# A change to a kernel

A Trainium2 kernel in raw Bass. Each change is traced through the code before it is run; then its result is given, and at the end why.

## The reference

~~~python
import numpy as np
import jax
import jax.numpy as jnp
def _softmax(x, axis=-1):
    return jax.nn.softmax(x, axis=axis)
def _gelu(x):
    return jax.nn.gelu(x, approximate=True)
def _silu(x):
    return jax.nn.silu(x)
def _sigmoid(x):
    return jax.nn.sigmoid(x)
def _layernorm(x, axis=-1, eps=1e-05):
    m = jnp.mean(x, axis=axis, keepdims=True)
    v = jnp.var(x, axis=axis, keepdims=True)
    return (x - m) / jnp.sqrt(v + eps)
def _scatter_add(tgt, idx, src, axis=0):
    return tgt.at[idx].add(src)
def _segment_sum(src, seg, n):
    return jax.ops.segment_sum(src, seg, n)
kernel_name = 'mk_flamingo_gated_d1_seqx_r4_4c2f77'
def setup_inputs(seed: int=0):
    np.random.seed(seed)
    _w = jnp.asarray
    def _rec_inputs():
        import jax
        import jax.numpy as jnp
        _rk = jax.random.key(seed)
        x = -0.0002928 + 1 * jax.random.normal(jax.random.fold_in(_rk, 1), (4, 1024, 256), jnp.float32)
        _lenS = 1024 - jax.random.randint(jax.random.fold_in(_rk, 7), (4,), 0, max(1, 1024 // 4) + 1, jnp.int32)
        _lenS2 = 64 - jax.random.randint(jax.random.fold_in(_rk, 8), (4,), 0, max(1, 64 // 4) + 1, jnp.int32)
        _ctx_1024P = jax.random.normal(jax.random.fold_in(_rk, 11), (4, 16, 256), jnp.float32)
        _ctx_1024c = jax.random.dirichlet(jax.random.fold_in(_rk, 511), 0.3 * jnp.ones((16,), jnp.float32), (4, 64))
        _ctx_1024t = jnp.einsum('bsk,bkd->bsd', _ctx_1024c, _ctx_1024P)
        _ctx_1024t = _ctx_1024t * jax.lax.rsqrt(jnp.mean(jnp.square(_ctx_1024t)) + 1e-12) * 0.953939
        ctx_1024 = -1.39393e-06 + 0.999914 * (_ctx_1024t + 0.3 * jax.random.normal(jax.random.fold_in(_rk, 611), (4, 64, 256), jnp.float32))
        _validS = jnp.arange(1024)[None, :] < _lenS[:, None]
        _validS2 = jnp.arange(64)[None, :] < _lenS2[:, None]
        _causal = jnp.tril(jnp.ones((1024, 1024), dtype=bool))
        mask_BxSxS2_if1 = jnp.where(jnp.ones((4, 1024, 64), dtype=bool), 1, 0).astype(jnp.int32)
        _g = jax.random.normal(jax.random.fold_in(_rk, 9001), (2, 1), jnp.float32)
        _g = jnp.sign(_g) * jnp.maximum(jnp.abs(_g), 1.0) + (_g == 0) * 1.0
        g_xattn = _g[0]
        g_ffn = _g[1]
        return (x, ctx_1024, mask_BxSxS2_if1, g_xattn, g_ffn)
    x, ctx_1024, mask_BxSxS2_if1, g_xattn, g_ffn = _rec_inputs()
    def _L0_xattn_setup():
        import jax, jax.numpy as jnp
        import numpy as np
        HIDDEN = 256
        HEADS = 16
        D_K = HIDDEN // HEADS
        B, S = (2, 512)
        def _split_heads(x):
            b, s, _ = x.shape
            return x.reshape(b, s, HEADS, D_K).transpose(0, 2, 1, 3)
        key = jax.random.key(seed)
        ks = jax.random.split(key, 12)
        sc = 1.0 / np.sqrt(HIDDEN)
        return {'q': jax.random.normal(ks[0], (B, S, HIDDEN), jnp.float32), 'k': jax.random.normal(ks[1], (B, S, HIDDEN), jnp.float32), 'v': jax.random.normal(ks[2], (B, S, HIDDEN), jnp.float32), 'mask': jnp.ones((B, S, S), jnp.int32), 'Wq': jax.random.normal(ks[3], (HIDDEN, HIDDEN), jnp.float32) * sc, 'bq': jnp.zeros((HIDDEN,), jnp.float32), 'Wk': jax.random.normal(ks[4], (HIDDEN, HIDDEN), jnp.float32) * sc, 'bk': jnp.zeros((HIDDEN,), jnp.float32), 'Wv': jax.random.normal(ks[5], (HIDDEN, HIDDEN), jnp.float32) * sc, 'bv': jnp.zeros((HIDDEN,), jnp.float32), 'Wo': jax.random.normal(ks[6], (HIDDEN, HIDDEN), jnp.float32) * sc, 'bo': jnp.zeros((HIDDEN,), jnp.float32)}
    _L0_xattn_all = _L0_xattn_setup()
    _L0_xattn_in = {k: v for k, v in _L0_xattn_all.items() if k in ('Wq', 'bq', 'Wk', 'bk', 'Wv', 'bv', 'Wo', 'bo')}
    del _L0_xattn_all
    def _L0_ffn_setup():
        import jax, jax.numpy as jnp
        import numpy as np
        B, S, H, FFN, E = (2, 512, 256, 1024, 8)
        key = jax.random.key(seed)
        k0, k1, k2, k3 = jax.random.split(key, 4)
        return {'hidden_states': jax.random.normal(k0, (B, S, H), dtype=jnp.float32), 'Wr': jax.random.normal(k1, (H, E), dtype=jnp.float32) * 0.02, 'br': jnp.zeros((E,), dtype=jnp.float32), 'W1': jax.random.normal(k2, (E, H, FFN), dtype=jnp.float32) * 0.02, 'W2': jax.random.normal(k3, (E, FFN, H), dtype=jnp.float32) * 0.02}
    _L0_ffn_all = _L0_ffn_setup()
    _L0_ffn_in = {k: v for k, v in _L0_ffn_all.items() if k in ('Wr', 'br', 'W1', 'W2')}
    del _L0_ffn_all
    return {'x': x, 'ctx_1024': ctx_1024, 'mask_BxSxS2_if1': mask_BxSxS2_if1, 'g_xattn': g_xattn, 'g_ffn': g_ffn, 'L0_xattn_Wq': _L0_xattn_in['Wq'], 'L0_xattn_bq': _L0_xattn_in['bq'], 'L0_xattn_Wk': _L0_xattn_in['Wk'], 'L0_xattn_bk': _L0_xattn_in['bk'], 'L0_xattn_Wv': _L0_xattn_in['Wv'], 'L0_xattn_bv': _L0_xattn_in['bv'], 'L0_xattn_Wo': _L0_xattn_in['Wo'], 'L0_xattn_bo': _L0_xattn_in['bo'], 'L0_ffn_Wr': _L0_ffn_in['Wr'], 'L0_ffn_br': _L0_ffn_in['br'], 'L0_ffn_W1': _L0_ffn_in['W1'], 'L0_ffn_W2': _L0_ffn_in['W2']}
def reference(x, ctx_1024, mask_BxSxS2_if1, g_xattn, g_ffn, L0_xattn_Wq, L0_xattn_bq, L0_xattn_Wk, L0_xattn_bk, L0_xattn_Wv, L0_xattn_bv, L0_xattn_Wo, L0_xattn_bo, L0_ffn_Wr, L0_ffn_br, L0_ffn_W1, L0_ffn_W2):
    import jax
    import jax.numpy as jnp
    def _L0_xattn_ref(q, k, v, mask, Wq, bq, Wk, bk, Wv, bv, Wo, bo):
        import jax, jax.numpy as jnp
        import numpy as np
        HIDDEN = 256
        HEADS = 16
        D_K = HIDDEN // HEADS
        B, S = (2, 512)
        def _split_heads(x):
            b, s, _ = x.shape
            return x.reshape(b, s, HEADS, D_K).transpose(0, 2, 1, 3)
        qh = _split_heads(q @ Wq.T + bq)
        kh = _split_heads(k @ Wk.T + bk)
        vh = _split_heads(v @ Wv.T + bv)
        scores = jnp.einsum('bhqd,bhkd->bhqk', qh, kh) / np.sqrt(D_K).astype(np.float32)
        scores = jnp.where(mask[:, None, :, :] == 0, jnp.float32(-1000000000.0), scores)
        probs = jax.nn.softmax(scores, axis=-1)
        ctx = jnp.einsum('bhqk,bhkd->bhqd', probs, vh)
        concat = ctx.transpose(0, 2, 1, 3).reshape(q.shape[0], -1, HIDDEN)
        return concat @ Wo.T + bo
    def _L0_ffn_ref(hidden_states, Wr, br, W1, W2):
        import jax, jax.numpy as jnp
        import numpy as np
        B, S, H, FFN, E = (2, 512, 256, 1024, 8)
        b, s, h = hidden_states.shape
        x = hidden_states.reshape(-1, h)
        route = jax.nn.sigmoid(x @ Wr + br)
        max_prob = jnp.max(route, axis=1, keepdims=True)
        max_ind = jnp.argmax(route, axis=1)
        out = jnp.zeros_like(x)
        n_experts = Wr.shape[1]
        for e in range(n_experts):
            mask = (max_ind == e)[:, None].astype(x.dtype)
            y = jax.nn.gelu(x @ W1[e], approximate=False) @ W2[e]
            out = out + mask * y
        out = out * max_prob
        return out.reshape(b, s, h)
    x = x + jnp.tanh(g_xattn[0]) * _L0_xattn_ref(_layernorm(x, axis=-1), ctx_1024, ctx_1024, mask_BxSxS2_if1, L0_xattn_Wq, L0_xattn_bq, L0_xattn_Wk, L0_xattn_bk, L0_xattn_Wv, L0_xattn_bv, L0_xattn_Wo, L0_xattn_bo)
    x = x + jnp.tanh(g_ffn[0]) * _L0_ffn_ref(_layernorm(x, axis=-1), L0_ffn_Wr, L0_ffn_br, L0_ffn_W1, L0_ffn_W2)
    return x
_drawn_inputs = setup_inputs
def setup_inputs(seed=0):
    import zlib
    import numpy as np
    out = dict(_drawn_inputs(seed))
    spreads = {'L0_xattn_bq': (0.0, 0.366),
     'L0_xattn_bk': (0.0, 0.8),
     'L0_xattn_bv': (0.0, 0.1),
     'L0_xattn_bo': (0.0, 0.1),
     'L0_ffn_br': (0.0, 0.1)}
    factors = {}
    for name, (base, spread) in spreads.items():
        noise = np.random.default_rng([zlib.crc32(name.encode()), seed]).standard_normal(out[name].shape)
        drawn = base * np.exp(spread * noise) if base else spread * noise
        out[name] = jnp.asarray(drawn.astype(out[name].dtype))
    for name, factor in factors.items():
        out[name] = (out[name] * factor).astype(out[name].dtype)
    return out
~~~

## The kernel

This version passes the check below. Parts that the changes do not touch are left out, as marked.

~~~python
import concourse.bass as bass
from concourse import mybir
from contextlib import ExitStack
B, S, H = 4, 1024, 256
SK = 64
NH, DK = 16, 16
E, F = 8, 1024
P = 128
HC = H // P
BLK, T = 512, 4
NBLK = B * S // BLK
NPAIR = NH // 2
BIG = float(2.0 ** 100)
TT = 256
# ... lines 15 to 19 left out
C_MEAN, C_RSTD, C_COEF, C_ID, ROW = H, H + 1, H + 2, H + 3, H + 4
# ... lines 21 to 26 left out
def wait(eng, sem, value, passed=None):
    if not isinstance(value, int) or value > 0:
        eng.wait_ge(sem, value)
        if passed is not None and not isinstance(value, int):
            eng.sem_inc(passed, 1)
# ... lines 32 to 55 left out
class Chain:
    def __init__(self, eng, sem, per):
        self.eng, self.sem, self.per = eng, sem, per
    def begin(self, k):
        self.base, self.n = self.per * k, 0
    def add(self, ins):
        self.n += 1
        return ins.then_inc(self.sem, 1)
    def sync(self):
        self.eng.wait_ge(self.sem, self.base + self.n)
    def link(self, ins):
        self.add(ins)
        self.sync()
    def end(self):
        assert self.n == self.per, (self.n, self.per)
def build(nc, x, ctxT, mask, maskT, g_xattn, g_ffn, WqT, bq, WkT, bk, WvT, bv, WoT, bo, Wr, br, W1, W2, out):
    f32, f32r, bf16, i32 = mybir.dt.float32, mybir.dt.float32r, mybir.dt.bfloat16, mybir.dt.int32
    ALU, ACT, AX = mybir.AluOpType, mybir.ActivationFunctionType, mybir.AxisListType
# ... lines 74 to 81 left out
    with ctx:
        def sem(name):
# ... lines 84 to 86 left out
        bank = {n: ctx.enter_context(nc.psum_tensor(n, [P, 512], f32))
                for n in ("X0", "X1", "S0", "S1", "T0", "T1", "O0", "O1")}
        X, SC, TS, O = ([bank[f"{n}{i}"] for i in range(2)] for n in "XSTO")
# ... lines 90 to 104 left out
        base = sb("base", [P, E], f32, A)
        tokid = sb("tokid", [P, T], f32, A)
        tokid_i = sb("tokid_i", [P, T], i32, A)
        prio = sb("prio", [P, E], f32, A)
# ... lines 109 to 111 left out
        tgt = sb("tgt", [P, 2], f32, A)
        bq_c = sb("bq_c", [P, HC], f32, A)
# ... lines 114 to 119 left out
        wo_h = sb("wo_h", [P, HC, H], f32r, A)
        wo_l = sb("wo_l", [P, HC, H], f32r, A)
# ... lines 122 to 132 left out
        xt = [sb(f"xt{i}", [P, T, H], f32, A) for i in range(2)]
# ... lines 134 to 137 left out
        st = sb("st", [P, T, 6], f32, A)
        mv = sb("mv", [P, T, 2], f32, A)
# ... lines 140 to 145 left out
        q_h = [sb(f"q_h{i}", [P, HC, BLK], f32r, A) for i in range(2)]
        q_l = [sb(f"q_l{i}", [P, HC, BLK], f32r, A) for i in range(2)]
# ... lines 148 to 155 left out
        c_h = sb("c_h", [P, HC, BLK], f32r, A)
        c_l = sb("c_l", [P, HC, BLK], f32r, A)
        pay = [sb(f"pay{i}", [P, T, ROW], f32, A) for i in range(2)]
# ... lines 159 to 164 left out
        e1 = sb("e1", [P, T, E], f32, A)
        pr = sb("pr", [P, T, E], f32, A)
        pm = sb("pm", [P, T], f32, A)
        eq = sb("eq", [P, T, E], f32, A)
        w_ = sb("w_", [P, T, E], f32, A)
        wm = sb("wm", [P, T], f32, A)
        onehot = sb("onehot", [P, T + 1, E], bf16, A)
        rk = sb("rk", [P, T, E], f32, A)
        rsel = sb("rsel", [P, T, E], f32, A)
        slot_f = sb("slot_f", [P, T], f32, A)
        slot = [sb(f"slot{i}", [P, T], i32, A) for i in range(2)]
# ... lines 176 to 190 left out
        s = {n: sem(n) for n in (
# ... lines 192 to 208 left out
        scat = [s["scat0"], s["scat1"]]
# ... lines 210 to 224 left out
        with nc.Block() as blk:
            @blk.sync
            def _(sp):
# ... lines 228 to 234 left out
                def load_x(n):
                    wait(sp, s["xn_ready"], T * (n.k - 1), s["sp_passed"])
                    sp.dma_start(xt[n.h][:], x_v[n.k]).then_inc(x_in[n.h], 16)
# ... lines 238 to 242 left out
                def load_rows(b):
                    if isinstance(b.k, int) and b.k < 2:
                        sp.wait_ge(s["setup_dve"], SETUP_DVE)
                    wait(sp, scat[b.h], 16 + 16 * T * b.m, s["sp_passed"])
                    sp.dma_start(pay[b.h][:, :, 0:H], x_v[b.k]).then_inc(rows_in[b.h], 16)
# ... lines 248 to 271 left out
                for e in range(E):
                    r = sp.value_load(padrow[0:1, e:e + 1], min_val=0, max_val=E * CAP - TT)
                    sp.dma_start(bins[bass.ds(r, TT), :].rearrange("(n p) c -> p n c", p=P),
                                 padding[:].unsqueeze(1).broadcast_to([P, TT // P, ROW])).then_inc(s["pads_done"], 16)
# ... lines 276 to 278 left out
            def _(pool):
# ... lines 280 to 284 left out
                def sync():
                    pool.wait_ge(s["pool_const"], n)
# ... lines 287 to 302 left out
                done(pool.affine_select(out=identf[:], in_=identf[:], compare_op=ALU.not_equal, fill=1.0,
                                        base=0, pattern=[[-1, P]], channel_multiplier=1))
                done(pool.affine_select(out=before_bf[:], in_=before_bf[:], compare_op=ALU.is_gt, fill=0.0,
                                        base=0, pattern=[[1, P]], channel_multiplier=-1))
                done(pool.affine_select(out=headmask[:], in_=headmask[:], compare_op=ALU.is_ge, fill=0.0,
                                        base=0, pattern=[[-DK, NH // 2]], channel_multiplier=1))
                done(pool.affine_select(out=sel_f[0:SK], in_=sel_f[0:SK], compare_op=ALU.not_equal, fill=1.0,
                                        base=0, pattern=[[0, NPAIR], [0, 2], [-1, SK]], channel_multiplier=1))
# ... lines 311 to 315 left out
                done(pool.affine_select(out=tri[:], in_=tri[:], compare_op=ALU.is_ge, fill=0.0,
                                        base=0, pattern=[[1, E], [-1, E]], channel_multiplier=0))
                sync()
                done(pool.affine_select(out=headmask[:], in_=headmask[:], compare_op=ALU.is_ge, fill=0.0,
                                        base=DK - 1, pattern=[[DK, NH // 2]], channel_multiplier=-1))
# ... lines 321 to 323 left out
                def spare_rows():
                    half = SPARE // 2
                    for h in range(2):
                        pool.dma_start(
                            bins[E * CAP + h * half:E * CAP + (h + 1) * half, :].rearrange("(n p) c -> p n c", p=P),
                            padding[:].unsqueeze(1).broadcast_to([P, half // P, ROW])).then_inc(scat[h], 16)
# ... lines 330 to 338 left out
                def bias_rows(b):
                    wait(pool, rows_in[b.h], 16 * (b.m + 1), s["pool_passed"])
                    pool.tensor_tensor(pay[b.h][:, :, 0:H], pay[b.h][:, :, 0:H],
                                       bo_b[:].unsqueeze(1).broadcast_to([P, T, H]),
                                       ALU.add).then_inc(s["xb_done"], 1)
                def rstd(b, moments, eps_out, result, ready, done_, steps):
                    wait(pool, ready, T * (b.k + 1), s["pool_passed"])
                    pool.tensor_scalar(eps_out[:], moments[:, :, 1], EPS, None, ALU.add).then_inc(steps, 1)
                    wait(pool, steps, b.k + 1, s["pool_passed"])
                    pool.tensor_tensor(result, eps_out[:], half_exp[:], ALU.pow).then_inc(done_, 1)
                def norm1_scales(n):
                    wait(pool, s["stat_ready"], T * (n.k + 1), s["pool_passed"])
                    wait(pool, s["x_centred"], T * n.k, s["pool_passed"])
                    pool.tensor_scalar(nm[:], mv[:, :, 0], -1.0, None, ALU.mult).then_inc(s["negated"], 1)
# ... lines 353 to 363 left out
                def scatter(b):
                    wait(pool, s["slot_ready"], b.k + 1, s["pool_passed"])
                    wait(pool, s["pay_ready"], 2 * (b.k + 1), s["pool_passed"])
                    wait(pool, s["rstd2_ready"], b.k + 1, s["pool_passed"])
                    for t in range(T):
                        pool.indirect_dma_start(
                            out=bins, out_offset=bass.IndirectOffsetOnAxis(ap=slot[b.h][:, t:t + 1], axis=0),
                            in_=pay[b.h][:, t, :], in_offset=None).then_inc(scat[b.h], 16)
# ... lines 372 to 383 left out
                def batch_keys(a):
                    if isinstance(a.k, int) and a.k == 0:
                        pool.wait_ge(s["setup_dve"], SETUP_DVE)
                        keys(a.m)
                        for m in range(1, B):
                            for ch in range(HC):
                                pool.tensor_tensor(
                                    kbd[:, m, ch, :].rearrange("p (h k) -> p h k", k=SK),
                                    kT_h[:, ch, m, :].bitcast(f32).unsqueeze(1).broadcast_to([P, NH // 2, SK]),
                                    headmask[:].unsqueeze(2).broadcast_to([P, NH // 2, SK]), ALU.mult)\
# ... lines 394 to 423 left out
                for h in range(2):
                    wait(pool, scat[h], 16 + 16 * T * NBLK // 2, s["pool_passed"])
            @blk.scalar
            def _(act):
# ... lines 428 to 430 left out
                act.activation(tgt[:], tg[:], ACT.Tanh).then_inc(s["setup_act"], 1)
                def norm1(n):
                    act.wait_ge(s["negated"], n.k + 1)
                    wait(act, s["xT_done"], HC * n.k)
                    for t in range(T):
                        act.activation(xn[:, t, :], xt[n.h][:, t, :], ACT.Identity, bias=nm[:, t:t + 1])\
# ... lines 437 to 442 left out
                def xn_hi(a, c):
                    act.wait_ge(s["xT_done"], HC * a.k + c + 1)
                    wait(act, s["q_done"], HC * a.k)
                    act.copy(xnT_h[:, c, :], X[c][:]).then_inc(s["xnT_hi"], 1)
                def q_hi(a):
                    for c in range(HC):
                        act.wait_ge(s["q_done"], HC * a.k + c + 1)
                        wait(act, s["tsc_done"], NPAIR * (a.k - 1))
                        act.activation(q_h[a.h][:, c, :], X[c][:], ACT.Identity, bias=bq_c[:, c:c + 1])\
                           .then_inc(s["q_hi"], 1)
                def maxima(a):
                    act.wait_ge(s["mxT_done"], a.k + 1)
                    act.copy(mx[a.h][SK:SK + NH, :], SC[0][0:NH, :]).then_inc(s["mx_ready"], 1)
                def exps(b, g):
                    if isinstance(b.k, int) and b.k == 0 and g == 0:
# ... lines 458 to 468 left out
                def sums(b, g):
                    act.wait_ge(s["pv_done"], NPAIR * b.k + 2 * g + 2)
                    v, r = 64 * (g % 2), 64 - 64 * (g % 2)
                    if g % 2 == 0:
                        wait(act, s["ctx_done"], 2 * (b.k - 1) + g // 2 + 1)
                        wait(act, (s["ctx_lo0"], s["ctx_lo1"])[g // 2], b.k)
                    act.copy(den[v:v + 64, g // 2, :], O[g % 2][r:r + 64, :]).then_inc(s["den_ready"], 1)
                    act.copy(cn[v:v + 64, g // 2, :], O[g % 2][v:v + 64, :]).then_inc(s["den_ready"], 1)
                def ctx_high(b):
                    act.wait_ge(s["ctx_done"], 2 * b.k + 1)
                    wait(act, s["wo_done"], T * b.k)
                    act.copy(c_h[:, 0, :], cn[:, 0, :]).then_inc(s["ctx_hi"], 1)
                def xn2_copy(c):
                    for i in range(HC):
                        act.wait_ge(s["x2T_done"], HC * c.k + i + 1)
                        act.copy(xn2T[:, i, :], X[i][:]).then_inc(s["xn2T_ready"], 1)
                def route_exp(c):
                    act.wait_ge(s["lg_done"], c.k + 1)
                    wait(act, s["ezT_done"], c.k)
                    act.activation(ez[:], X[1][0:E, :], ACT.Exp, bias=nbr_c[:, 0:1], scale=-1.0)\
                       .then_inc(s["ez_ready"], 1)
                def step(n, a, b, c, d):
# ... lines 491 to 497 left out
                    if a is not None:
                        q_hi(a)
# ... lines 500 to 521 left out
            def _(dve):
                su = Chain(dve, s["setup_dve"], SETUP_DVE)
                su.begin(0)
                su.add(dve.memset(vbd_h[:].bitcast(f32), 0.0))
                su.add(dve.memset(vbd_l[:].bitcast(f32), 0.0))
                def key_setup():
                    dve.wait_ge(s["keys_in"], 16 * (HC + 2))
                    for c in range(HC):
                        dve.wait_ge(s["setup_pe"], c + 1)
                        su.add(dve.tensor_scalar(kT[:, c], X[c][:, 0:B * SK].rearrange("p (b k) -> p b k", b=B),
                                                 bk_c[:, c:c + 1], DK ** -0.5, ALU.add, ALU.mult))
                    assert su.n == KEYS_DVE
                    su.sync()
                    su.link(dve.tensor_copy(kT_h[:], kT[:]))
                    su.add(dve.tensor_tensor(kT_l[:], kT[:], kT_h[:].bitcast(f32), ALU.subtract))
                    dve.wait_ge(s["pool_const"], POOL_CONST)
                    for c in range(HC):
                        su.add(dve.tensor_tensor(
                            kbd[:, 0, c, :].rearrange("p (h k) -> p h k", k=SK),
                            kT_h[:, c, 0, :].bitcast(f32).unsqueeze(1).broadcast_to([P, NH // 2, SK]),
                            headmask[:].unsqueeze(2).broadcast_to([P, NH // 2, SK]), ALU.mult))
                    dve.wait_ge(s["wq_in"], 32)
                    su.link(dve.tensor_copy(wq_h[:], wq_t))
                    su.add(dve.tensor_tensor(wq_l[:], wq_t, wq_h[:].bitcast(f32), ALU.subtract))
                    assert su.n == QUERIES_DVE
                def late_setup():
                    dve.wait_ge(s["wv_in"], 32)
                    for n in range(2):
                        dve.wait_ge(s["setup_pe"], 3 + n)
                        su.link(dve.tensor_tensor(vf[n], SC[n][:].rearrange("p (b c) -> p b c", b=2),
                                                  bv_b.unsqueeze(1).broadcast_to([P, 2, H]), ALU.add))
                        su.link(dve.tensor_copy(v_h[:, 2 * n:2 * n + 2, :], vf[n]))
                        su.add(dve.tensor_tensor(v_l[:, 2 * n:2 * n + 2, :], vf[n],
                                                 v_h[:, 2 * n:2 * n + 2, :].bitcast(f32), ALU.subtract))
                    assert su.n == VALUES_DVE
                    dve.wait_ge(s["setup_act"], 1)
                    su.link(dve.tensor_scalar(wos, wo_t, tgt[:, 0:1], None, ALU.mult))
                    su.link(dve.tensor_copy(wo_h[:], wos))
                    su.add(dve.tensor_tensor(wo_l[:], wos, wo_h[:].bitcast(f32), ALU.subtract))
                    su.add(dve.tensor_scalar(bo_b[:], bo_r, tgt[:, 0:1], None, ALU.mult))
                    for h2 in range(2):
                        for i in range(4):
                            o = P * i + (SK if i < 2 else 0) + 2 * DK * (i % 2) + DK * h2
                            su.add(dve.memset(vbd_h[h2 * SK:(h2 + 1) * SK].rearrange("p c i n -> p c (i n)")
                                              [:, :, o:o + DK].bitcast(f32), 1.0))
                    dve.wait_ge(s["router_in"], 32)
                    su.add(dve.tensor_scalar(nbr_c[:], br_c[:], -1.0, None, ALU.mult))
                    su.add(dve.tensor_copy(sel[:], sel_f.rearrange("p j h k -> p j (h k)")))
                    su.add(dve.tensor_reduce(halfmask[:], headmask[:].rearrange("p (a h) -> p h a", h=2), AX.X, ALU.add))
                    su.add(dve.tensor_copy(ecap[:], ecap_i[:]))
                    su.add(dve.tensor_copy(base[:], ecap_i[:]))
                    su.add(dve.tensor_copy(tokid[:], tokid_i[:]))
                    su.add(dve.tensor_copy(prio[:], prio_i[:]))
                    su.add(dve.tensor_copy(th[:], th_i[:]))
                    su.add(dve.tensor_copy(ti[:], ti_i[:]))
                    su.end()
                def place_values(m):
                    wait(dve, s["pv_done"], NPAIR * 2 * m)
                    for src, dst in ((v_h, vbd_h), (v_l, vbd_l)):
                        for h2 in range(2):
                            r = slice(h2 * SK, (h2 + 1) * SK)
                            dve.tensor_copy(
                                dst[r, :, :, DK * h2:DK * h2 + DK],
                                src[r, m, :].rearrange("p (c i h d) -> p c i h d", i=4, h=2, d=DK)[:, :, :, h2, :])\
                                .then_inc(s["v_ready"], 1)
                def norm_stats(b, src, stats, moments, ready, ch):
                    for t in range(T):
                        ch.add(dve.bn_stats(stats[:, t, :], src[:, t, 0:H]))
                    wait(dve, ch.sem, ch.base + ch.n, s["dve_passed"])
                    for t in range(T):
# ... lines 592 to 613 stand in the diff
                        dve.wait_ge(s["tok_scored"], n + 1)
                        if t == 0 and c == 0:
                            wait(dve, s["mxT_done"], a.k)
                        dve.tensor_reduce(smax[:, t, c * 8:c * 8 + 8], SC[c][:].rearrange("p (h k) -> p h k", k=SK),
                                          AX.X, ALU.max).then_inc(s["max_done"], 1)
                cch = Chain(dve, s["chain_ctx"], 1)
                def context(b, c):
                    cch.begin(HC * b.k + c)
                    dve.wait_ge(s["den_ready"], 8 * b.k + 4 * c + 4)
                    wait(dve, s["ctx_done"], 2 * b.k + c)
                    cch.link(dve.reciprocal(rden[:], den[:, c, :]))
                    dve.tensor_tensor(cn[:, c, :], cn[:, c, :], rden[:], ALU.mult).then_inc(s["ctx_done"], 1)
                c2h = Chain(dve, s["chain_high"], 1)
                def split_context(c):
                    dve.wait_ge(s["ctx_done"], 2 * (c.k + 1))
                    wait(dve, s["wo_done"], T * c.k)
                    c2h.begin(c.k)
                    c2h.link(dve.tensor_copy(c_h[:, 1, :], cn[:, 1, :]))
                    dve.tensor_tensor(c_l[:, 1, :], cn[:, 1, :], c_h[:, 1, :].bitcast(f32), ALU.subtract)\
                       .then_inc(s["ctx_lo1"], 1)
                def residual(b):
                    for u in range(2):
                        dve.wait_ge(s["wo_done"], T * b.k + 2 * u + 2)
                        if u == 0:
                            dve.wait_ge(s["xb_done"], b.k + 1)
                        dve.tensor_tensor(pay[b.h][:, 2 * u:2 * u + 2, 0:H],
                                          SC[u][:].rearrange("p (t c) -> p t c", t=2),
                                          pay[b.h][:, 2 * u:2 * u + 2, 0:H], ALU.add).then_inc(s["x1_done"], 1)
                def norm2_stats(c):
                    ln2c.begin(c.k)
                    dve.wait_ge(s["x1_done"], 2 * (c.k + 1))
                    norm_stats(c, pay[c.h], st2, mv2, s["stat2_ready"], ln2c)
                def norm2(c):
                    dve.wait_ge(s["rstd2_ready"], c.k + 1)
                    wait(dve, s["x2T_done"], HC * c.k)
                    for t in range(T):
                        dve.tensor_scalar(xn2[:, t, :], pay[c.h][:, t, 0:H], mv2[:, t, 0:1],
                                          pay[c.h][:, t, C_RSTD:C_RSTD + 1], ALU.subtract, ALU.mult)\
# ... lines 652 to 708 stand in the diff
                    if a is not None:
                        maxes(a, 0)
                    if c is not None:
                        norm2(c)
                    if a is not None:
                        maxes(a, 1)
                        maxes(a, 2)
                        maxes(a, 3)
                    if b is not None:
                        context(b, 0)
                    if n is not None:
                        last(n)
                run_blocks(dve, step)
                tc = Chain(dve, s["chain_tab"], 10)
                tc.begin(0)
                dve.wait_ge(s["chain_slot"], 4 * NBLK)
                tc.link(dve.tensor_tensor(cnt[:], base[:], ecap[:], ALU.subtract))
                tc.link(dve.tensor_tensor(over[:], cnt[:].unsqueeze(2).broadcast_to([P, E, MIN_TILES]),
                                          th[:].unsqueeze(1).broadcast_to([P, E, MIN_TILES]), ALU.is_gt))
                tc.link(dve.tensor_reduce(ntl[:], over[:], AX.X, ALU.add))
                tc.link(dve.tensor_tensor(ctri[:], tri[:], ntl[:].unsqueeze(1).broadcast_to([P, E, E]), ALU.mult))
                tc.link(dve.tensor_reduce(cend[:], ctri[:], AX.X, ALU.add))
                tc.link(dve.tensor_tensor(ge[:], cend[:].unsqueeze(1).broadcast_to([P, NT, E]),
                                          ti[:].unsqueeze(2).broadcast_to([P, NT, E]), ALU.is_le))
                tc.add(dve.tensor_reduce(et[:], ge[:], AX.X, ALU.add))
                tc.link(dve.tensor_tensor(gen[:], ge[:], ntl[:].unsqueeze(1).broadcast_to([P, NT, E]), ALU.mult))
                tc.link(dve.tensor_reduce(cs[:], gen[:], AX.X, ALU.add))
                tc.link(dve.tensor_tensor(cs[:], ti[:], cs[:], ALU.subtract))
                tc.end()
                tl = Chain(dve, s["chain_tab2"], 3)
                tl.begin(0)
                tl.link(dve.tensor_scalar(cs[:], cs[:], float(TT), None, ALU.mult))
                tl.add(dve.scalar_tensor_tensor(row_f[:, 0, :], et[:], float(CAP), cs[:], ALU.mult, ALU.add))
                tl.link(dve.tensor_scalar(row_f[:, 1, :], et[:], float(E - 1), None, ALU.min))
                tl.end()
                dve.tensor_copy(padrow[:], base[:])
# ... lines 745 to 747 left out
            def _(pe):
                pe.wait_ge(s["keys_in"], 16 * (HC + 2))
                for oc in range(HC):
                    for c in range(HC):
                        mm = pe.matmul(X[oc][:, 0:B * SK], wk_t[:, c, oc * P:(oc + 1) * P],
                                       ctx_t[:, c, :, 0, :], start=(c == 0), stop=(c == HC - 1))
                    mm.then_inc(s["setup_pe"], 1)
                pe.wait_ge(s["keys_twice"], 1)
                pe.wait_ge(s["wv_in"], 32)
                for b in range(B):
                    for c in range(HC):
                        mm = pe.matmul(SC[b // 2][:, (b % 2) * H:(b % 2 + 1) * H],
                                       ctx_t[:, c, b].rearrange("p d k -> p (d k)"), wv_t[:, c, :],
                                       start=(c == 0), stop=(c == HC - 1))
                    if b % 2:
                        mm.then_inc(s["setup_pe"], 1)
                pe.wait_ge(s["pool_const"], POOL_CONST)
                pe.wait_ge(s["setup_dve"], KEYS_DVE)
                def product(o, terms):
                    for n, (l, r) in enumerate(terms):
                        mm = pe.matmul(o, l, r, start=(n == 0), stop=(n == len(terms) - 1))
                    return mm
                def turn_x(a, c):
                    wait(pe, s["q_ready"], HC * a.k)
# ... lines 772 to 775 left out
                    for t in range(T):
                        if c == 0:
                            pe.wait_ge(s["xn_ready"], T * a.k + t + 1)
                        mm = pe.transpose(X[c][:, t * P:(t + 1) * P], xn[:, t, c * P:(c + 1) * P], identf[:])
                    mm.then_inc(s["xT_done"], 1)
                def queries(a):
                    if isinstance(a.k, int) and a.k == 0:
                        pe.wait_ge(s["setup_dve"], QUERIES_DVE)
                    pe.wait_ge(s["xnT_ready"], HC * (a.k + 1))
                    for oc in range(HC):
                        o = slice(oc * P, (oc + 1) * P)
                        product(X[oc][:], [(w[:, c, o], z[:, c, :]) for c in range(HC) for w, z in
                                           ((wq_h, xnT_h), (wq_l, xnT_h), (wq_h, xnT_l))])\
                            .then_inc(s["q_done"], 1)
                def token_scores(a, t):
                    pe.wait_ge(s["q_hi"], HC * (a.k + 1))
                    pe.wait_ge(s["tmask_ready"], a.k + 1)
                    if isinstance(a.k, int) and a.k == 0:
                        pe.wait_ge(s["setup_dve"], VALUES_DVE)
                    if isinstance(a.k, int) and a.k == 2:
                        pe.wait_ge(s["kbd_ready"], HC * (B - 1))
                    for c in range(HC):
# ... lines 798 to 803 left out
                        pe.matmul(SC[c][:], q_h[a.h][:, c, t * P:(t + 1) * P], kbd[:, a.m, c, :],
                                  start=True, stop=False)
                        pe.matmul(SC[c][:], ident_bf[:], mb[a.h][:, t, :].unsqueeze(1).broadcast_to([P, NH // 2, SK]),
                                  start=False, stop=True).then_inc(s["tok_scored"], 1)
                def turn_maxima(a):
                    pe.wait_ge(s["max_done"], HC * T * (a.k + 1))
                    for t in range(T):
                        mm = pe.transpose(SC[0][0:NH, t * P:(t + 1) * P], smax[:, t, :], identf[:])
                    mm.then_inc(s["mxT_done"], 1)
                def key_scores(b, g):
                    if isinstance(b.k, int) and b.k == 0 and g == 0:
                        pe.wait_ge(s["setup_dve"], SETUP_DVE)
                    if g == 0:
# ... lines 817 to 819 left out
                        pe.wait_ge(s["q_ready"], HC * (b.k + 1))
                    for j in (2 * g, 2 * g + 1):
                        wait(pe, s["exp_done"], NPAIR * b.k + j - 1)
                        pe.matmul(TS[j % 2][:], sel[:, j, :], mx[b.h][:], start=True, stop=False)
                    for n, (kk, qq) in enumerate(((kp_h, q_h), (kp_l, q_h), (kp_h, q_l))):
                        for j in (2 * g, 2 * g + 1):
                            r, c = slice(32 * (j % 4), 32 * (j % 4) + 32), j // 4
                            mm = pe.matmul(TS[j % 2][:], kk[r, c, :], qq[b.h][r, c, :], start=False, stop=(n == 2))
                            if n == 2:
                                mm.then_inc(s["tsc_done"], 1)
                def values(b, g):
                    if g >= 2:
                        pe.wait_ge(s["den_ready"], 8 * b.k + 2 * g - 2)
                    if g == 0:
                        pe.wait_ge(s["v_ready"], 4 * (b.m + 1))
                    if g == 0:
                        wait(pe, s["onehot_ready"], b.k - 1)
                    if g == 1:
                        wait(pe, s["slot_ready"], b.k - 1)
                    for j in (2 * g, 2 * g + 1):
                        i = j % NPB
                        pe.wait_ge(s["p_low"], NPAIR * b.k + j + 1)
                        for n, (vv, pp) in enumerate(((vbd_h, p_h), (vbd_l, p_h), (vbd_h, p_l))):
                            v = vv[:, j // 4].rearrange("p i n -> p (i n)")[:, P * (j % 4):P * (j % 4 + 1)]
                            mm = pe.matmul(O[g % 2][:], v, pp[i][:], start=(j % 2 == 0 and n == 0),
                                           stop=(j % 2 == 1 and n == 2))
# ... lines 846 to 860 stand in the diff
                        for t in range(T):
                            if i == 0:
                                pe.wait_ge(s["xn2_ready"], T * c.k + t + 1)
                            mm = pe.transpose(X[i][:, t * P:(t + 1) * P], xn2[:, t, i * P:(i + 1) * P], identf[:])
                        mm.then_inc(s["x2T_done"], 1)
                def logits(c):
                    pe.wait_ge(s["xn2T_ready"], HC * (c.k + 1))
                    for i in range(HC):
                        mm = pe.matmul(X[1][0:E, :], wr_sb[:, i, :], xn2T[:, i, :], start=(i == 0), stop=(i == HC - 1))
                    mm.then_inc(s["lg_done"], 1)
                def turn_logits(c):
                    wait(pe, s["ez_ready"], c.k + 1, s["pe_passed"])
                    wait(pe, s["den_ready"], 8 * (c.k + 2) - 2 if not isinstance(c.k, int) or c.k + 2 <= NBLK else 8 * NBLK,
                         s["pe_passed"])
                    for t in range(T):
                        mm = pe.transpose(O[0][:, t * E:(t + 1) * E], ez[:, t * P:(t + 1) * P], identf[0:E, 0:E])
                    mm.then_inc(s["ezT_done"], 1)
                def ranks(c):
                    pe.wait_ge(s["onehot_ready"], c.k + 1)
                    pe.wait_ge(s["den_ready"], 8 * (min(c.k + 2, NBLK) if isinstance(c.k, int) else c.k + 2))
                    o = O[1][:, 0:(T + 1) * E].rearrange("p (t e) -> p t e", e=E)
                    for t in range(T):
                        pe.matmul(o[:, t + 1:T + 1, :], ones_bf[:],
                                  onehot[:, t:t + 1, :].broadcast_to([P, T - t, E]),
                                  start=(t == 0), stop=False, skip_group_check=True)
                    mm = pe.matmul(o, before_bf[:], onehot[:], start=False, stop=True, skip_group_check=True)
                    mm.then_inc(s["rank_done"], 1)
# ... lines 888 to 933 left out
        xe = sb("xe", [P, 2, H], f32)
# ... lines 935 to 938 left out
        w2_h = [sb(f"w2_h{i}", [P, FC, H], f32r) for i in range(2)]
        w2_l = [sb(f"w2_l{i}", [P, FC, H], f32r) for i in range(2)]
# ... lines 941 to 944 left out
        o_sb = [sb(f"o{i}", [P, 2, H], f32) for i in range(2)]
        o_idx = [sb(f"o_idx{i}", [P, 2], i32) for i in range(2)]
        HB = [bank[n] for n in ("S0", "S1", "T0", "T1")]
        (w1_in, w2_in), (g_in, osc) = w_in, ([s[f"{n}{i}"] for i in range(2)] for n in ("g_in", "osc"))
        with nc.Block() as blk:
# ... lines 950 to 991 left out
            def _(act):
# ... lines 993 to 1000 left out
                def rows_high(a):
                    act.wait_ge(s["xeT_done"], a.k + 1)
                    act.copy(xeT_h[:].rearrange("p c n -> p (c n)"), X[0][:]).then_inc(s["xeT_hi"], 1)
# ... lines 1004 to 1023 left out
            def _(dve):
                def w1_low(w):
                    dve.wait_ge(s["w1_hi"], w.k + 1)
                    dve.tensor_tensor(w1_l[w.h][:], w1_raw[w.h][:], w1_h[w.h][:].bitcast(f32), ALU.subtract)\
                       .then_inc(s["w1_ready"], 1)
                def w2_low(a):
                    dve.wait_ge(s["w2_hi"], a.k + 1)
                    dve.tensor_tensor(w2_l[a.h][:], w2_raw[a.h][:], w2_h[a.h][:].bitcast(f32), ALU.subtract)\
                       .then_inc(s["w2_ready"], 1)
                def normalize(a):
# ... lines 1034 to 1036 left out
                    for t in range(2):
                        dve.tensor_scalar(xe[:, t, :], g[:, t, 0:H], g[:, t, C_MEAN:C_MEAN + 1],
                                          g[:, t, C_RSTD:C_RSTD + 1], ALU.subtract, ALU.mult).then_inc(s["xe_ready"], 1)
                def hidden_low(a, u):
                    dve.wait_ge(s["h_hi"], NU * a.k + u + 1)
                    dve.tensor_tensor(h_l[a.h][:, 2 * u:2 * u + 2, :], h_f[u][:],
                                      h_h[a.h][:, 2 * u:2 * u + 2, :].bitcast(f32), ALU.subtract).then_inc(s["h_ready"], 1)
                def rows_low(a):
                    dve.wait_ge(s["xeT_hi"], a.k + 1)
                    dve.tensor_tensor(xeT_l[:].rearrange("p c n -> p (c n)"), X[0][:],
                                      xeT_h[:].rearrange("p c n -> p (c n)").bitcast(f32), ALU.subtract)\
                       .then_inc(s["xeT_ready"], 1)
                def output(b, t):
                    g = g_sb[b.h]
                    if t == 0:
                        wait(dve, osc[b.h], 32 * b.m)
                        dve.tensor_copy(o_idx[b.h][:], g[:, :, C_ID])
                    dve.wait_ge(s["y_done"], 2 * b.k + t + 1)
                    dve.scalar_tensor_tensor(o_sb[b.h][:, t, :], O[t][:, 0:H], g[:, t, C_COEF:C_COEF + 1],
                                             g[:, t, 0:H], ALU.mult, ALU.add).then_inc(s["o_ready"], 1)
# ... lines 1057 to 1074 left out
            def _(pe):
                def turn(a):
                    wait(pe, s["xeT_ready"], a.k)
                    for t in range(2):
                        pe.wait_ge(s["xe_ready"], 2 * a.k + t + 1)
                        for c in range(HC):
                            mm = pe.transpose(X[0][:, c * TT + t * P:c * TT + (t + 1) * P],
                                              xe[:, t, c * P:(c + 1) * P], identf[:])
                    mm.then_inc(s["xeT_done"], 1)
                def first_layer(a, u):
# ... lines 1085 to 1088 left out
                    for f in (2 * u, 2 * u + 1):
# ... lines 1090 to 1092 left out
                        for n, (l, r) in enumerate(terms):
                            mm = pe.matmul(HB[u][:, (f % 2) * TT:(f % 2 + 1) * TT], l, r,
                                           start=(n == 0), stop=(n == len(terms) - 1))
                    mm.then_inc(s["l1_done"], 1)
                def second_layer(b, t, chunks):
# ... lines 1098 to 1101 left out
                    for f in chunks:
                        if t == 0 and f % 2 == 0:
                            pe.wait_ge(s["h_ready"], NU * b.k + f // 2 + 1)
                        for n, (hh, ww) in enumerate(((h_h, w2_h), (h_h, w2_l), (h_l, w2_h))):
                            mm = pe.matmul(O[t][:, 0:H], hh[b.h][:, f, z], ww[b.h][:, f, :],
                                           start=(f == 0 and n == 0), stop=(f == FC - 1 and n == 2))
                    if chunks[-1] == FC - 1:
                        mm.then_inc(s["y_done"], 1)
# ... lines 1110 to 1151 left out
~~~

## The check

Each version is built for the chip and then run in the instruction-level simulator with its race detector on. The run must end, and the outputs must be finite and agree with the reference within bounds. A version can fail by a data race, a semaphore race, a deadlock, NaN or inf, wrong values, a read of memory that it has not written, or a refusal by the build. The simulator fills memory that was never written with NaN and refuses most reads of bytes that still belong to an earlier tile.

## Change 1, to the kernel above

~~~diff
--- before.py
+++ after.py
@@ -592,22 +592,26 @@
                         dve.bn_aggr(moments[:, t, :], stats[:, t, :]).then_inc(ready, 1)
                 lnc = Chain(dve, s["stats1"], T)
                 ln2c = Chain(dve, s["stats2"], T)
-                def norm1_stats(n):
+                def x_ready(n):
                     dve.wait_ge(x_in[n.h], 16 * (n.m + 1))
                     wait(dve, s["x_centred"], T * n.k, s["dve_passed"])
                     lnc.begin(n.k)
-                    norm_stats(n, xt[n.h], st, mv, s["stat_ready"], lnc)
+                def x_stats(n, t):
+                    lnc.add(dve.bn_stats(st[:, t, :], xt[n.h][:, t, :]))
+                def x_moments(n, t):
+                    if t == 0:
+                        wait(dve, lnc.sem, lnc.base + T, s["dve_passed"])
+                    dve.bn_aggr(mv[:, t, :], st[:, t, :]).then_inc(s["stat_ready"], 1)
                 def xn_lo(a):
                     for c in range(HC):
                         dve.wait_ge(s["xnT_hi"], HC * a.k + c + 1)
                         dve.tensor_tensor(xnT_l[:, c, :], X[c][:], xnT_h[:, c, :].bitcast(f32), ALU.subtract)\
                            .then_inc(s["xnT_ready"], 1)
-                def q_lo(a):
-                    for c in range(HC):
-                        dve.wait_ge(s["q_hi"], HC * a.k + c + 1)
-                        dve.scalar_tensor_tensor(q_l[a.h][:, c, :], X[c][:], bq_c[:, c:c + 1],
-                                                 q_h[a.h][:, c, :].bitcast(f32), ALU.add, ALU.subtract)\
-                           .then_inc(s["q_ready"], 1)
+                def q_lo(a, c):
+                    dve.wait_ge(s["q_hi"], HC * a.k + c + 1)
+                    dve.scalar_tensor_tensor(q_l[a.h][:, c, :], X[c][:], bq_c[:, c:c + 1],
+                                             q_h[a.h][:, c, :].bitcast(f32), ALU.add, ALU.subtract)\
+                       .then_inc(s["q_ready"], 1)
                 def maxes(a, t):
                     for c in range(HC):
                         n = HC * T * a.k + HC * t + c
@@ -652,57 +656,87 @@
                            .then_inc(s["xn2_ready"], 1)
                     dve.tensor_copy(pay[c.h][:, :, C_MEAN], mv2[:, :, 0]).then_inc(s["pay_ready"], 1)
                 rch = Chain(dve, s["chain_route"], 7)
-                def route(c):
+                def route(n, c):
+                    def stats(t):
+                        if n is not None:
+                            x_stats(n, t)
+                    if n is not None:
+                        x_ready(n)
                     rch.begin(c.k)
                     dve.wait_ge(s["ezT_done"], c.k + 1)
-                    rch.link(dve.tensor_scalar(e1[:], O[0][:, 0:T * E].rearrange("p (t e) -> p t e", e=E),
-                                               1.0, None, ALU.add))
-                    rch.link(dve.reciprocal(pr[:], e1[:]))
-                    rch.link(dve.tensor_reduce(pm[:], pr[:], AX.X, ALU.max))
-                    rch.link(dve.tensor_tensor(eq[:], pr[:], pm[:].unsqueeze(2).broadcast_to([P, T, E]), ALU.is_equal))
-                    rch.link(dve.tensor_tensor(w_[:], eq[:], prio[:].unsqueeze(1).broadcast_to([P, T, E]), ALU.mult))
-                    rch.link(dve.tensor_reduce(wm[:], w_[:], AX.X, ALU.max))
+                    rch.add(dve.tensor_scalar(e1[:], O[0][:, 0:T * E].rearrange("p (t e) -> p t e", e=E),
+                                              1.0, None, ALU.add))
+                    stats(0)
+                    rch.sync()
+                    rch.add(dve.reciprocal(pr[:], e1[:]))
+                    stats(1)
+                    rch.sync()
+                    rch.add(dve.tensor_reduce(pm[:], pr[:], AX.X, ALU.max))
+                    stats(2)
+                    rch.sync()
+                    rch.add(dve.tensor_tensor(eq[:], pr[:], pm[:].unsqueeze(2).broadcast_to([P, T, E]), ALU.is_equal))
+                    stats(3)
+                    rch.sync()
+                    rch.add(dve.tensor_tensor(w_[:], eq[:], prio[:].unsqueeze(1).broadcast_to([P, T, E]), ALU.mult))
+                    dve.tensor_scalar(pay[c.h][:, :, C_COEF], pm[:], tgt[:, 1:2], None, ALU.mult)
+                    rch.sync()
+                    rch.add(dve.tensor_reduce(wm[:], w_[:], AX.X, ALU.max))
+                    dve.tensor_copy(pay[c.h][:, :, C_ID], tokid[:]).then_inc(s["pay_ready"], 1)
+                    rch.sync()
                     dve.tensor_tensor(onehot[:, 0:T, :], w_[:], wm[:].unsqueeze(2).broadcast_to([P, T, E]),
                                       ALU.is_equal).then_inc(s["onehot_ready"], 1)
-                    dve.tensor_scalar(pay[c.h][:, :, C_COEF], pm[:], tgt[:, 1:2], None, ALU.mult)
-                    dve.tensor_copy(pay[c.h][:, :, C_ID], tokid[:]).then_inc(s["pay_ready"], 1)
-                    rch.link(dve.tensor_scalar(tokid[:], tokid[:], float(BLK), None, ALU.add))
+                    rch.add(dve.tensor_scalar(tokid[:], tokid[:], float(BLK), None, ALU.add))
+                    if n is not None:
+                        for t in range(T):
+                            x_moments(n, t)
+                    rch.sync()
                     rch.end()
                 sch = Chain(dve, s["chain_slot"], 4)
-                def slots(c):
-                    sch.begin(c.k)
-                    dve.wait_ge(s["rank_done"], c.k + 1)
-                    sch.link(dve.tensor_tensor(rk[:], O[1][:, 0:T * E].rearrange("p (t e) -> p t e", t=T),
-                                               base[:].unsqueeze(1).broadcast_to([P, T, E]), ALU.add))
-                    sch.add(dve.tensor_tensor(base[:], base[:], O[1][:, T * E:(T + 1) * E], ALU.add))
-                    sch.add(dve.tensor_tensor(rsel[:], rk[:], onehot[:, 0:T, :], ALU.mult))
-                    sch.sync()
-                    sch.link(dve.tensor_reduce(slot_f[:], rsel[:], AX.X, ALU.add))
-                    sch.end()
-                    dve.wait_ge(scat[c.h], 16 + 16 * T * c.m)
-                    dve.tensor_copy(slot[c.h][:], slot_f[:]).then_inc(s["slot_ready"], 1)
-                def first(n):
-                    norm1_stats(n)
-                    if isinstance(n.k, int) and n.k == 0:
+                def slots_and_q_lo(c, a):
+                    if c is not None:
+                        sch.begin(c.k)
+                        dve.wait_ge(s["rank_done"], c.k + 1)
+                        sch.add(dve.tensor_tensor(rk[:], O[1][:, 0:T * E].rearrange("p (t e) -> p t e", t=T),
+                                                  base[:].unsqueeze(1).broadcast_to([P, T, E]), ALU.add))
+                    if a is not None:
+                        q_lo(a, 0)
+                    if c is not None:
+                        sch.sync()
+                        sch.add(dve.tensor_tensor(base[:], base[:], O[1][:, T * E:(T + 1) * E], ALU.add))
+                        sch.add(dve.tensor_tensor(rsel[:], rk[:], onehot[:, 0:T, :], ALU.mult))
+                    if a is not None:
+                        q_lo(a, 1)
+                    if c is not None:
+                        sch.sync()
+                        sch.link(dve.tensor_reduce(slot_f[:], rsel[:], AX.X, ALU.add))
+                        sch.end()
+                        dve.wait_ge(scat[c.h], 16 + 16 * T * c.m)
+                        dve.tensor_copy(slot[c.h][:], slot_f[:]).then_inc(s["slot_ready"], 1)
+                def first(n, d):
+                    if d is not None:
+                        route(n, d)
+                    else:
+                        x_ready(n)
+                        for t in range(T):
+                            x_stats(n, t)
+                        for t in range(T):
+                            x_moments(n, t)
+                    if n is not None and isinstance(n.k, int) and n.k == 0:
                         key_setup()
                 def last(n):
                     xn_lo(n)
                     if isinstance(n.k, int) and n.k == 0:
                         late_setup()
                 def step(n, a, b, c, d):
-                    if n is not None:
-                        first(n)
-                    if d is not None:
-                        route(d)
+                    if n is not None or d is not None:
+                        first(n, d)
                     if b is not None and b.h == 0:
                         place_values(b.m)
                     if c is not None:
                         context(c, 1)
                         split_context(c)
-                    if a is not None:
-                        q_lo(a)
-                    if d is not None:
-                        slots(d)
+                    if a is not None or d is not None:
+                        slots_and_q_lo(d, a)
                     if c is not None:
                         residual(c)
                         norm2_stats(c)
@@ -846,15 +880,20 @@
                         mm.then_inc(s["pv_done"], 1)
                 def project(b):
                     pe.wait_ge(s["ctx_lo0"], b.k + 1)
-                    pe.wait_ge(s["ctx_lo1"], b.k + 1)
                     k = min(b.k + 2, NBLK) if isinstance(b.k, int) else b.k + 2
                     pe.wait_ge(s["max_done"], HC * T * k)
                     pe.wait_ge(s["mx_ready"], k)
-                    for t in range(T):
-                        z = slice(t * P, (t + 1) * P)
-                        product(SC[t // 2][:, (t % 2) * H:(t % 2 + 1) * H],
-                                [(l[:, c, z], w[:, c, :]) for c in range(HC) for l, w in
-                                 ((c_h, wo_h), (c_h, wo_l), (c_l, wo_h))]).then_inc(s["wo_done"], 1)
+                    for c in range(HC):
+                        if c == 1:
+                            pe.wait_ge(s["ctx_lo1"], b.k + 1)
+                        for t in range(T):
+                            z = slice(t * P, (t + 1) * P)
+                            for n, (l, w) in enumerate(((c_h, wo_h), (c_h, wo_l), (c_l, wo_h))):
+                                mm = pe.matmul(SC[t // 2][:, (t % 2) * H:(t % 2 + 1) * H], l[:, c, z], w[:, c, :],
+                                               start=(c == 0 and t % 2 == 0 and n == 0), stop=(c == 1 and t % 2 == 1 and n == 2),
+                                               skip_group_check=True)
+                            if c == 1:
+                                mm.then_inc(s["wo_done"], 1)
                 def turn_x2(c):
                     pe.wait_ge(s["q_ready"], HC * min(c.k + 3, NBLK) if isinstance(c.k, int) else HC * (c.k + 3))
                     for i in range(HC):
~~~

### Trace

1. The diff, hunk by hunk.
   - `norm1_stats` becomes `x_ready`, `x_stats`, `x_moments` (`st`, `mv`, `stats1`, `stat_ready`, `x_centred`, `x_in`). `q_lo` takes one `c` (`q_l`, `X[c]`, `q_ready`).
   - `route(n, c)` interleaves `bn_stats` of block n with the routing chain, moves the `C_COEF` and `C_ID` writes ahead of `onehot`, and puts `bn_aggr` after the `tokid` update.
   - `slots_and_q_lo(c, a)` merges the slot chain (`chain_slot`, `rk`, `base`, `rsel`) with `q_lo`. `first` and `step` are rewired.
   - `project` runs `c` outside `t`, moves the `ctx_lo1` wait to `c == 1`, and changes start/stop on SC[0] and SC[1].

2. Offsets between pipeline blocks. `turn_x2(c)` waits `q_ready` at HC*(c.k+3) and `q_lo(a)` reaches HC*(a.k+1), so a = c+2. `values(b, 0)` waits `onehot_ready` at b.k-1, so b = d+2. The working order is n = a+1, a = b+1, b = c+1, c = d+1.

3. Chain counts. The route chain adds e1, pr, pm, eq, w_, wm, tokid: 7, equal to `per` 7. The slot chain adds rk (1), base and rsel (3), slot_f (4): equal to 4, and the tail wait of 4*NBLK on `chain_slot` still holds. `lnc` adds T = 4 per block and `x_moments(n, 0)` waits base+4 before any `bn_aggr`. For k = 0 that is 4; for k = 3 it is 16.

4. Operands in `route`. Is `pm` complete when `C_COEF` reads it? `rch.sync()` after `stats(2)` waits for count 3, which is `pm`. `wm` is synced at 6 before `onehot`. `C_COEF` carries no increment, but the later `C_ID` copy on that engine does, and `scatter` waits for 2 per block: `C_MEAN` in the previous step and `C_ID` here. Both new positions keep COEF before ID, with one `rch.sync` between them.

5. `st` and `mv` reuse. `x_ready` waits `x_in[n.h]` at 16*(n.m+1) and `x_centred` at T*n.k before the first `bn_stats`. The writes now land later than before, behind the same wait. With d None the else branch does ready, four stats, four moments. With n None `stats` does nothing and the moments are skipped. The guard `n is not None or d is not None` prevents a None `x_ready`.

6. New dependency: `stat_ready(n)` now follows `ezT_done(d)`. Could PE need block n before `turn_logits(d)`? `turn_x(n)` waits `q_ready` HC*n.k, which is `q_lo(a)`, and DVE issues that after `route(d)` in both versions. Thus `turn_logits(d)` already precedes `turn_x(n)`. A second path goes through ACT: `norm1(n)` waits `negated`, and if it stands ahead of `q_hi(a)` while PE runs `token_scores(a, .)` before `turn_logits(d)`, a cycle forms. The ACT and PE step bodies are left out, so this path cannot be closed from print. `turn_logits` waits only for `ez_ready(d)` and `den_ready` 8*(d+2)-2, both of the previous step, so nothing printed makes it late.

7. New dependency: `q_lo(a, 0)` now follows `rank_done(d)`. PE waits on `q_ready` through block a in `turn_x2(c)` and `turn_x(n)`. `turn_x2(c)` also waits `xn2_ready(c)`, which DVE issues after the slot work in both versions, so `ranks(d)` precedes it. For `turn_x(n)`: `turn_x2` writes X with only a `q_ready` wait and none on `xnT_ready(n)`, so `turn_x(n)` has to come after it. `key_scores(b, 0)` needs HC*(b.k+1), met one step earlier. `ranks(d)` needs `onehot_ready` d+1 and `den_ready` 8*(d+2), neither of which needs `q_lo(a)`. No cycle through these lines.

8. In the merged slots, rk is synced at 1 before `base` is changed and before `rsel` reads rk; count 3 is synced before the reduce. `q_lo(a, 1)` waits `q_hi` HC*a.k+2, and both of its inputs are complete under that wait. O[1] is read only after `rank_done`.

9. `project` written bits. Bank SC[0], c=0: t=0 n=0 has start and clears the whole 2 KiB bank over four quadrants, as the Trainium skill's PSUM page describes. Columns 0:256 are written. t=1 has no start, so columns 256:512 have clear bits and are overwritten, then added to. SC[1] gets its own start at t=2. At c=1 no start occurs and all four regions accumulate three more products. Six products per region, the same set as before. The first region never carries stop itself; the PSUM page gives stop no effect, and `skip_group_check=True` is already used in `ranks`.

10. The `ctx_lo1` wait leaves c=0. Those matmuls read only `c_h[:, 0]` and `c_l[:, 0]`, covered by `ctx_lo0`. c=1 waits before reading chunk 1. Did `ctx_lo1` also protect SC from `residual` of the previous block? For the last block, max_done is capped at NBLK and does not prove it. But PE ran `turn_x2` of the previous block, which waited on `xn2_ready`, behind `x1_done` 2*(c.k+1). That closes the last trip. Middle trips also have `max_done` of the maxes issued after that residual.

11. Readers of `wo_done`. It still gains T per block, now at c=1. `residual(u)` waits T*b.k+2u+2, so SC[0] is finished at t=1, while PE then writes SC[1], another bank. `ctx_high` and `split_context` wait T*k of the previous block, whose last increment follows all reads of chunks 0 and 1.

12. Weighing. No printed line gives a race, a wrong count or a bad flag. The riskiest new access is the early c=0 write into SC, closed by `pe.wait_ge(s["max_done"], HC * T * k)` and, on the last trip, the `xn2_ready` wait. The remaining doubt is the unseen step order in step 6, which would give a deadlock. The forecast is a pass.

Verdict before the run: it passes the check (chance of passing: 82 in 100).

### Result

The version passed the check.

## Why change 1 passed

A near version gave wrong values:

~~~text
output 0 (4, 1024, 256): relative error 2.095e-01 (under 2e-2 is asked for); farthest at (2, 32, 134): 0.5108336806297302 for -1.160401701927185
~~~

From that version to this one:

~~~diff
--- before.py
+++ after.py
@@ -891,5 +891,5 @@
                             for n, (l, w) in enumerate(((c_h, wo_h), (c_h, wo_l), (c_l, wo_h))):
                                 mm = pe.matmul(SC[t // 2][:, (t % 2) * H:(t % 2 + 1) * H], l[:, c, z], w[:, c, :],
-                                               start=(c == 0 and n == 0), stop=(c == 1 and n == 2),
+                                               start=(c == 0 and t % 2 == 0 and n == 0), stop=(c == 1 and t % 2 == 1 and n == 2),
                                                skip_group_check=True)
                             if c == 1:
~~~

The riskiest place is `project`. With `c` now outside `t`, two accumulation groups are open at once in each bank: `t` = 0 and 1 share `SC[0]`, 2 and 3 share `SC[1]`. The deciding rule, from the Trainium skill's PSUM page, is that a starting matmul clears the written-bits of the whole 2 KiB bank in the quadrants it writes, not only its own columns. A matmul without start adds where the bit is set and overwrites where it is clear.

The passing line `start=(c == 0 and t % 2 == 0 and n == 0)` starts once per bank. The odd tile's columns 256:512 are then clear, so its first product overwrites and the rest add. All six products of each tile survive.

The near version has `start=(c == 0 and n == 0)`. The start of `t` = 1 clears the bits of `t` = 0, and `t` = 3 does the same to `t` = 2. At `c` = 1 the first product of each even tile overwrites its chunk-0 sum, so three of six products are lost. The two versions differ only in the start/stop line, and the message is finite wrong values, 2.095e-01 against 2e-2. Row 32 likely lies in an even tile; the layout line of `x_v` is left out. The early chunk-0 matmuls read only chunk 0, and `if c == 1:` guards the `ctx_lo1` wait.

On a chip. No chip run of this version is shown, and a pass in the simulator leaves that open.

The trace in hindsight. The forecast was right. Step 9 decided it: one start per bank, odd columns overwritten first, six products per region. 

Step 10 rests its last trip on `turn_x2` preceding `project` on PE, which the left-out step body would have to show. A better-printed path is that DVE issues `context(b, 0)` after `residual(c)`, and `project` still waits for `ctx_lo0`, whose producer is left out. Steps 6 and 7 depend partly on the left-out PE and ACT order. The run finished, so the deadlock left open in step 6 did not occur in the simulator.

To carry over. When a loop swap keeps several column groups of one PSUM bank open together, list every start in issue order and check that only the first matmul in that bank and quadrant has it.
